# First row chunk of the adjacency transposed on the TensorEngine through two PSUM banks, with a small rebalancing of the sign blocks

A Trainium2 kernel in raw Bass, reviewed for correctness before it was run.

## The reference

~~~python
import numpy as np
import jax
import jax.numpy as jnp
def _softmax(x, axis=-1):
    return jax.nn.softmax(x, axis=axis)
def _gelu(x):
    return jax.nn.gelu(x, approximate=True)
def _silu(x):
    return jax.nn.silu(x)
def _sigmoid(x):
    return jax.nn.sigmoid(x)
def _layernorm(x, axis=-1, eps=1e-5):
    m = jnp.mean(x, axis=axis, keepdims=True)
    v = jnp.var(x, axis=axis, keepdims=True)
    return (x - m) / jnp.sqrt(v + eps)
def _scatter_add(tgt, idx, src, axis=0):
    return tgt.at[idx].add(src)
def _segment_sum(src, seg, n):
    return jax.ops.segment_sum(src, seg, n)
kernel_name = 'mk_adj_resnorm_d1_adj_256_2992c4'
def setup_inputs(seed: int = 0):
    np.random.seed(seed)
    _w = jnp.asarray
    def _rec_inputs():
        import jax
        import jax.numpy as jnp
        _gk = jax.random.key(seed)
        x = -0.000929 + 1 * jax.random.normal(jax.random.fold_in(_gk, 1), (8192, 256), jnp.float32)
        _a = jax.random.bernoulli(jax.random.fold_in(_gk, 2), 0.000976562, (8192, 8192))
        _a = jnp.logical_or(_a, jnp.swapaxes(_a, -1, -2))
        _a = jnp.logical_or(_a, jnp.eye(8192, dtype=bool))
        adj = _a.astype(jnp.int32)
        return x, adj
    x, adj = _rec_inputs()
    def _L0_gnn_setup():
        import jax, jax.numpy as jnp
        import numpy as np
        N = 4096
        IN_F = 256
        OUT_F = 64
        HEADS = 4
        NEG_SLOPE = 0.2
        key = jax.random.key(seed)
        k1, k2, k3, k4 = jax.random.split(key, 4)
        x = jax.random.normal(k1, (N, IN_F), dtype=jnp.float32)
        W = jax.random.normal(k2, (HEADS, IN_F, OUT_F), dtype=jnp.float32) * (1.0 / np.sqrt(IN_F))
        a = jax.random.normal(k3, (HEADS, 2 * OUT_F), dtype=jnp.float32) * (1.0 / np.sqrt(2 * OUT_F))
        adj_matrix = jax.random.randint(k4, (N, N), 0, 2, dtype=jnp.int32)
        return {'x': x, 'W': W, 'a': a, 'adj_matrix': adj_matrix}
    _L0_gnn_all = _L0_gnn_setup()
    _L0_gnn_in = {k: v for k, v in _L0_gnn_all.items() if k in ('W', 'a', )}
    del _L0_gnn_all
    return {
        "x": x,
        "adj": adj,
        "L0_gnn_W": _L0_gnn_in["W"],
        "L0_gnn_a": _L0_gnn_in["a"],
    }
def reference(x, adj, L0_gnn_W, L0_gnn_a):
    import jax
    import jax.numpy as jnp
    def _L0_gnn_ref(x, W, a, adj_matrix):
        import jax, jax.numpy as jnp
        import numpy as np
        N = 4096
        IN_F = 256
        OUT_F = 64
        HEADS = 4
        NEG_SLOPE = 0.2
        heads, in_f, out_f = W.shape
        n = x.shape[0]
        xt = jnp.einsum('ni,hio->hno', x, W)
        src = jnp.einsum('hnf,hf->hn', xt, a[:, :out_f])
        dst = jnp.einsum('hnf,hf->hn', xt, a[:, out_f:])
        e = jax.nn.leaky_relu(src[:, :, None] + dst[:, None, :], NEG_SLOPE)
        mask = (adj_matrix > 0)[None, :, :]
        e = jnp.where(mask, e, -jnp.inf)
        attention = jax.nn.softmax(e, axis=2)
        h_prime = jnp.einsum('hij,hjf->hif', attention, xt)
        return h_prime.transpose(1, 0, 2).reshape(n, heads * out_f)
    x = _layernorm(x + _L0_gnn_ref(x, L0_gnn_W, L0_gnn_a, adj), axis=-1)
    return x
_drawn_inputs = setup_inputs
def setup_inputs(seed=0):
    import zlib
    import numpy as np
    out = dict(_drawn_inputs(seed))
    spreads = {}
    factors = {}
    for name, (base, spread) in spreads.items():
        noise = np.random.default_rng([zlib.crc32(name.encode()), seed]).standard_normal(out[name].shape)
        drawn = base * np.exp(spread * noise) if base else spread * noise
        out[name] = jnp.asarray(drawn.astype(out[name].dtype))
    for name, factor in factors.items():
        out[name] = (out[name] * factor).astype(out[name].dtype)
    return out
~~~

## The kernel before

This version passed the check below.

Parts that the change does not touch are left out, as marked.

~~~python
import concourse.bass as bass
from concourse import mybir
from contextlib import ExitStack
def gat_residual_norm(nc: bass.Bass, x: bass.AP, adj: bass.AP, W: bass.AP, a: bass.AP, out: bass.AP):
    fp32 = mybir.dt.float32
    fp16 = mybir.dt.float16
    fp8 = mybir.dt.float8e4
    bf16 = mybir.dt.bfloat16
    u32 = mybir.dt.uint32
    i32 = mybir.dt.int32
    i8 = mybir.dt.int8
    u8 = mybir.dt.uint8
    ALU = mybir.AluOpType
    ACT = mybir.ActivationFunctionType
    AX = mybir.AxisListType
    RMAX = bass.bass_isa.ReduceOp.max
    P = 128
    N, F = x.shape
    H, _, O = W.shape
    B = 4
    T = 8
    CW = B * P
    RW = T * P
    NG = N // CW
    NC = N // RW
    NP = NC * H
    R = N // P
    KF = F // P
    VO = O + 1
    HV = 4 * VO
    SV = B * HV
    WX = F + P // 4
    NQ = NG // 4
    NB = 4
    NX = 8
    NS = 2
    HALF = NG // 2
    UN = NG
    SLOPE = 0.2
    EPS = 1e-5
    LOW = 2.0 ** 14
    EDGE = (0x10101010, 0x08080808)
    BELOW = (15.0, 7.0)
    assert N % RW == 0 and F == KF * P and H == 4 and H * O == F and NG % NB == 0
    ctx = ExitStack()
    with ctx:
        def sb(name, shape, dt):
            return ctx.enter_context(nc.sbuf_tensor(name, shape, dt))
        def sem(name):
            return ctx.enter_context(nc.semaphore(name))
        AT = sb("AT", [P, 2, HALF, RW], u32)
# ... lines 52 to 57 left out
        M = sb("M", [P, H], fp32)
# ... lines 59 to 73 left out
        VR = 10240
# ... lines 75 to 77 left out
        XW = B * F
# ... lines 79 to 82 left out
        prod = words(21632, KF * F).rearrange("p (k h o) -> p k h o", k=KF, h=H)
        sd = [words(23680 + n * CW, CW) for n in range(NS)]
        s_all, dM, tM, tN, tP, e2 = [words(22144 + n * R * H, R * H).rearrange("p (r h) -> p r h", h=H) for n in range(6)]
        e1 = dM
        late = AT[:, 1].rearrange("p m i -> p (m i)").bitcast(fp32)
        xg = [late[:, n * XW:(n + 1) * XW].rearrange("p (b f) -> p b f", b=B) for n in range(NX)]
        UW = B * H * VO
        U1, U2 = [[late[:, n * UW:(n + 1) * UW].rearrange("p (h b v) -> p h b v", b=B, h=H) for n in ns] for ns in ((0, 1), (2, 3))]
        acc = ctx.enter_context(nc.psum_tensor("acc", [P, 6, 512], fp32))
        s_dram = nc.dram_tensor("s_rows", [H, N], fp32, kind="Internal").ap()
        v_dram = nc.dram_tensor("v_parts", [H, NG, P, SV], fp16, kind="Internal").ap()
        w_in = sem("w_in")
        a_in = sem("a_in")
        x_in = [sem(f"x_in{n}") for n in range(NX)]
        ident_set = sem("ident_set")
        prod_done = sem("prod_done")
        wx_done = sem("wx_done")
        xTp_done = sem("xTp_done")
        xT_done = sem("xT_done")
# ... lines 102 to 116 left out
        hi_done = sem("hi_done")
        lo_done = sem("lo_done")
        v_out = [sem(f"v_out{n}") for n in range(3)]
        v_in = [sem(f"v_in{g}") for g in range(NG)]
        raw_in = [sem(f"raw_in{k}") for k in range(4)]
        first_done = sem("first_done")
        conv_done = sem("conv_done")
        merge_done = sem("merge_done")
        turned = [sem("turned0"), sem("turned1")]
        row_in = [sem("row_in0"), sem("row_in1")]
        cmp_done = sem("cmp_done")
        sgn_done = sem("sgn_done")
        pos_done = sem("pos_done")
        neg_done = sem("neg_done")
        sums_done = sem("sums_done")
        part_done = sem("part_done")
        low_done = sem("low_done")
        u_done = sem("u_done")
        wden_done = sem("wden_done")
# ... lines 136 to 147 left out
        out_done = sem("out_done")
        norm_last = sem("norm_last")
        eps_added = sem("eps_added")
        out_last = sem("out_last")
        pe_passed = sem("pe_passed")
        pool_passed = sem("pool_passed")
        dve_passed = sem("dve_passed")
        block = ctx.enter_context(nc.Block())
        adj_v = adj.rearrange("(c v z p t) (m w) -> c m v z p t w", v=2, z=2, p=P, t=2, w=2 * CW)
        x_v = x.rearrange("(g b p) f -> g p b f", p=P, b=B)
        res_v = x.rearrange("(c t p) f -> c p t f", p=P, t=T)
        out_v = out.rearrange("(c t p) f -> c p t f", p=P, t=T)
        s_v = s_dram.rearrange("h (c w) -> h c w", w=RW)
        sgnu = sgn.bitcast(u8)
        pos = sgn.bitcast(fp8)
        sq = srow.rearrange("p n (q i) -> p n q i", q=4)
        dflat = d_all[:, :, :].rearrange("p r h -> p (r h)")
        def word(t, n):
            return t[:, n].rearrange("p q b i -> p (q b i)").bitcast(u32)
        def edges(c, g):
            return AT[:, c % 2, g // 2]
        def bits(n):
            return nat[:, n].rearrange("p (z w t) -> p z t w", z=2, t=2)
        def columns(U, plane):
            k = U % 2 * 2
            return raw[:, k:k + 2, :, plane * CW:(plane + 1) * CW].rearrange("p z t w -> p z t w")
        def xt_of(n):
            return acc[:, 2 * n:2 * n + 2, :].rearrange("p k n -> p (k n)").rearrange("p (b h o) -> p h b o", b=B, h=H)
        def e_row(e, g):
            return e[:, g * B:(g + 1) * B, :].rearrange("p b h -> p h b")
        def e_of(e, g):
# ... lines 179 to 183 left out
        def slot(t, cd):
            q = t * 2 + cd
            return (q // 3, (q % 3) * 2 * VO) if q < 12 else (q // 2 - 2, (q % 2) * 2 * VO)
        PARTS = ((0, 6), (6, 12), (12, 16))
        PART_OF_ROWS = (0, 0, 0, 1, 1, 1, 2, 2)
        ROWS_OF_PART = (slice(0, 3), slice(3, 6), slice(6, 8))
# ... lines 190 to 197 left out
        AHEAD = 2
        def first_columns_at(c, s):
            if c:
                return [s // 4] if s % 4 == 0 else []
            if s < NG:
                return [U - UN for U in range(HALF, UN) if AHEAD + (U - HALF) * 4 // 3 == s]
            return [(s - NG) // 3] if (s - NG) % 3 == 0 else []
        def last_columns_at(c, s):
            if c:
                return [s // 4] if s % 4 == 2 else []
            if s < NG:
                return first_columns_at(0, s)
            return [(s - NG) // 3] if (s - NG) % 3 == 1 else []
        def merged_at(c, s):
            if c:
                return [s // 4] if s % 4 == 3 else []
            if s < NG:
                return [U - UN for U in range(HALF, UN) if AHEAD + 1 + (U - HALF) * 4 // 3 == s]
            return [(s - NG) // 3] if (s - NG) % 3 == 2 else []
        def first_columns_with(g):
            return [1 + g // 2] if g % 2 == 0 and g < NG - 2 else []
        def last_columns_with(g):
            return [1 + g // 2] if g % 2 == 1 and g < NG - 2 else []
        def merged_with(g):
            return [g // 2] if g % 2 == 0 and g > 0 else []
        def stage(g):
            return (g + 2) % 3
        def staged(g):
            return v_out[stage(g)], 16 * (g // 3 + 1)
        def last_x_under(q):
            return min(NG, -(-(VR + (q + 1) * SV // 2) // XW)) - 1
        SIGNS_WITH = {9: 0, 11: 1, 13: 2, 15: 3}
        def scalar_blocks(g, first=False, last=False):
            if first:
                return B - 1 if g % 4 == 3 else B
            return B - g % 2 if not last else B if g == 0 else B - 1
        def compared(g, h, first, last):
            if first:
                return h * NQ + (g + 1) // 4
            return h * (NG - 1) + g if last else h * HALF + (g + 1) // 2
        def compared_ahead(c):
            return (c - 1) * H * HALF + H * NQ
        def measured_at(s, last):
            if last:
                return [2 * (s - 12), 2 * (s - 12) + 1] if 12 <= s < NG else []
            steps = (13, 15, NG + 3, NG + 5, NG + 13, NG + 15, 2 * NG + 3, 2 * NG + 5)
            return [steps.index(s)] if s in steps else []
        def normalised_at(s, last):
            if last:
                steps = (NG + 8, NG + 13, 2 * NG + 3, 2 * NG + 8, 2 * NG + 13, 3 * NG + 3, 3 * NG + 8, 3 * NG + 13)
            else:
                steps = (3 * NG + 3, 3 * NG + 7, 3 * NG + 11, 3 * NG + 15, 4 * NG + 3, 4 * NG + 7, 4 * NG + 11, 4 * NG + 15)
            return [steps.index(s)] if s in steps else []
        def sums4():
            return u.rearrange("p (t c) v -> p t c v", c=2)
        @block.sync
        def _(sp):
            for k in range(KF):
                sp.dma_start(Wx[:, k, 0:F].rearrange("p (h o) -> p h o", h=H),
                             W[:, k * P:(k + 1) * P, :].rearrange("h p o -> p h o")).then_inc(w_in, 16)
            sp.dma_start(aB, a.rearrange("(q h) n -> q h n", q=1).broadcast_to([P, H, 2 * O])).then_inc(a_in, 16)
            def load(c, U):
                if c or U > 1:
                    sp.wait_ge(conv_done, c * UN + U - 1)
                for z in range(2):
                    k = U % 2 * 2 + z
                    sp.dma_start(raw[:, k], adj_v[c, U // 2, U % 2, z]).then_inc(raw_in[k], 16)
            def turn(c, U):
                sp.wait_ge(merge_done, c * UN + U + 1)
                sp.dma_start_transpose(AT[:, c % 2, U // 2, U % 2 * CW:(U % 2 + 1) * CW].bitcast(bf16)
                                       .rearrange("p (r i) -> p r i", i=P),
                                       nat[:, U % 2].bitcast(bf16)).then_inc(turned[U % 2], 16)
            def load_x(g):
                sp.dma_start(xg[g % NX], x_v[g]).then_inc(x_in[g % NX], 16)
            def load_rows(c, h):
                sp.dma_start(srow[:, h % 2, :], s_v[h, c].partition_broadcast(P)).then_inc(row_in[h % 2], 16)
            def load_V(h, g):
                sp.dma_start(Vr[:, g * SV:(g + 1) * SV], v_dram[h, g]).then_inc(v_in[g], 16)
            for g in range(NX):
                load_x(g)
            for g in range(NX, NG):
                sp.wait_ge(xTp_done, g - NX + 1)
                load_x(g)
            for U in range(3):
                load(0, U)
            turn(0, 0)
            for g in range(NG):
                sp.wait_ge(lo_done, g + 1)
                sp.dma_start(v_dram[:, g].rearrange("h p v -> p h v"),
                             Vst[stage(g)].rearrange("p h b v -> p h (b v)")).then_inc(v_out[stage(g)], 16)
                for U in merged_with(g):
                    turn(0, U)
                for U in last_columns_with(g):
                    load(0, U + 2)
                if g == 6:
                    for n in range(NS):
                        sp.wait_ge(s_out[n], 16 * NG // NS)
                    sp.wait_ge(proj_done, 6)
                    load_rows(0, 0)
                for q in range(NG):
                    if q < 11 and last_x_under(q) == g:
                        sp.wait_ge(proj_done, g + 1)
                        sp.wait_ge(*staged(q))
                        load_V(0, q)
            sp.wait_ge(*staged(NG - 3))
            for q in range(11, NG):
                sp.wait_ge(*staged(NG - 2 if q < NG - 1 else NG - 1))
                load_V(0, q)
            def chunk(c, first=False, more=2):
                if not first and more:
                    sp.wait_ge(neg_done, H * NG * c + 4)
                for h in range(H):
                    for g in range(NG):
                        s = h * NG + g
                        z = s - 2
                        for U in merged_at(c, s):
                            if more or U < 0:
                                turn(c + 1 if U >= 0 else c, U % UN)
                        for U in last_columns_at(c, s):
                            ahead = (U + 2) // UN + 1
                            if ahead <= more:
                                load(c + ahead, (U + 2) % UN)
                        if not (first and z < 0) and not (more == 0 and h == H - 1 and g >= 2):
                            sp.wait_ge(sums_done, 4 * NG * c + z + 5)
                            load_V((z // NG + 1) % H, z % NG)
                        if g == 3 and h < H - 1:
                            load_rows(c, h + 1)
                        if g == 3 and h == H - 1 and more:
                            load_rows(c + 1, 0)
            chunk(0, first=True)
            for c in range(1, NC - 2):
                chunk(c)
            chunk(NC - 2, more=1)
            chunk(NC - 1, more=0)
            for part in range(3):
                if part < 2:
                    sp.wait_ge(norm_done, T * (NC - 1) + ROWS_OF_PART[part].stop)
                else:
                    sp.wait_ge(norm_last, 1)
                sp.dma_start(out_v[NC - 1][:, ROWS_OF_PART[part]], y[(NC - 1) % 2][:, ROWS_OF_PART[part]]).then_inc(out_last, 16)
            sp.wait_ge(out_last, 48)
        @block.gpsimd
        def _(pool):
            nc.gpsimd.memset(ident[:, :], 0.0).then_inc(ident_set, 1)
            pool.wait_ge(ident_set, 1)
            nc.gpsimd.affine_select(out=ident[:, :], in_=ident[:, :], compare_op=ALU.not_equal, fill=1.0,
                                    base=0, pattern=[[-1, P]], channel_multiplier=1).then_inc(ident_set, 1)
            nc.gpsimd.memset(half[:, :], -0.5).then_inc(ident_set, 1)
# ... lines 346 to 355 left out
            def deviation(c):
                pool.wait_ge(mv_done, c + 1)
                pool.sem_inc(pool_passed, 1)
                nc.gpsimd.tensor_scalar(rstd[:, :], mv[:, :, 1], EPS, None, ALU.add).then_inc(pow_done, 1)
                pool.wait_ge(pow_done, 2 * c + 1)
                nc.gpsimd.tensor_tensor(out=rstd[:, :], in0=rstd[:, :], in1=half[:, :], op=ALU.pow).then_inc(pow_done, 1)
# ... lines 362 to 375 left out
            def shares(p):
# ... lines 377 to 379 left out
                pool.wait_ge(wden_done, p + 1)
                nc.gpsimd.tensor_tensor(out=den[:, :], in0=wden[:, :, 0], in1=wden[:, :, 1], op=ALU.add).then_inc(den_done, 1)
                pool.wait_ge(rden_done, p + 1)
                nc.gpsimd.tensor_tensor(out=share[:, :, :], in0=w, in1=rden[:, :].unsqueeze(2).broadcast_to([P, T, 2]),
# ... lines 384 to 405 left out
        def _(act):
            def store_s(q):
                act.wait_ge(sd_done, q + 1)
                for z in range(4):
                    act.dma_start(s_dram[:, (4 * q + z) * CW:(4 * q + z + 1) * CW],
                                  sd[q % NS][z * P // 4:z * P // 4 + H, :]).then_inc(s_out[q % NS], 16)
            for g in range(NG):
                act.wait_ge(xTp_done, g + 1)
                nc.scalar.activation(xT[g].rearrange("p k b q -> p (k b q)"),
                                     acc[:, g % 2 * 2:g % 2 * 2 + 2, :].rearrange("p k n -> p (k n)"), ACT.Copy).then_inc(xT_done, 1)
                if g > 3 and g % 4 == 3:
                    store_s(g // 4 - 1)
            store_s(NQ - 1)
            act.wait_ge(exp_in, 4)
            nc.scalar.activation(e2, dM, ACT.Exp, scale=SLOPE).then_inc(exp_done, 1)
            act.wait_ge(exp_done, 1)
            nc.scalar.activation(e1, dM, ACT.Exp).then_inc(exp_done, 1)
            nc.scalar.activation(ab[:, :, :, 0], tN, ACT.Exp)
            nc.scalar.activation(ab[:, :, :, 1], tP, ACT.Exp).then_inc(ab_done, 1)
            def sign(g, h, b):
                r = (g * B + b) * H + h
                return nc.scalar.activation(sgn[:, g % NB, :, b, :], sq[:, h % 2], ACT.Sign,
                                            bias=dflat[:, r:r + 1], scale=-1.0)
            for g in range(NG):
                n = g % 2
                act.wait_ge(U_done, 2 * g + 2)
                act.wait_ge(ecol_done, 2 * g + 2)
                if g > 2:
                    act.wait_ge(*staged(g - 3))
                elif g == 0:
                    for z in range(NS):
                        act.wait_ge(s_out[z], 16 * NG // NS)
                    act.wait_ge(sdT_done, NQ)
                nc.scalar.activation(V_part(stage(g), 0), rows_of(U1[n]), ACT.Copy, scale=1.0 / LOW).then_inc(hi_done, 1)
                nc.scalar.activation(V_part(stage(g), 2), rows_of(U2[n]), ACT.Copy, scale=1.0 / LOW).then_inc(hi_done, 1)
                if g in SIGNS_WITH:
                    z = SIGNS_WITH[g]
                    act.wait_ge(nd_done, 1)
                    act.wait_ge(proj_done, 4)
                    act.wait_ge(row_in[0], 16)
                    for b in range(scalar_blocks(z, True)):
                        ins = sign(z, 0, b)
                    ins.then_inc(sgn_done, 1)
            def low(p, part):
                if part < 2:
                    act.wait_ge(part_done, 2 * p + part + 1)
                else:
                    act.wait_ge(sums_done, (p + 1) * NG + 4)
                if p == 0 and part == 0:
                    act.wait_ge(*staged(NG - 2))
                if part == 0:
                    act.wait_ge(added, p + 1)
                nc.scalar.activation(u_part(part), acc_part(part, 1), ACT.Copy, scale=1.0 / LOW).then_inc(low_done, 1)
            def normalise(c, n, ts):
                if ts:
                    act.wait_ge(shift_done, 2 * c + 2)
                for t in ts:
                    nc.scalar.activation(y[n][:, t, :], y[n][:, t, :], ACT.Identity, bias=shift[:, t:t + 1],
                                         scale=rstd[:, t:t + 1]).then_inc(norm_done, 1)
            def chunk(c, n, first=False, second=False, last=False):
                for h in range(H):
                    p = c * H + h
                    act.wait_ge(row_in[h % 2], 32 * c + 16 * (h // 2 + 1))
                    for g in range(len(SIGNS_WITH) if first and h == 0 else 0, NG):
                        act.wait_ge(sums_done, p * NG + g + 1)
                        blocks = scalar_blocks(g, first, last)
                        for b in range(blocks):
                            ins = sign(g, h, b)
                            if b == blocks - 1:
                                ins.then_inc(sgn_done, 1)
                            if g == 2 and b < 3 and not (first and h == 0):
                                low(p - 1, b)
                        if not first and not second:
                            normalise(c - 2, n, normalised_at(H * NG + h * NG + g, False))
                        if not first:
                            normalise(c - 1, 1 - n, normalised_at(h * NG + g, last))
            chunk(0, 0, first=True)
            chunk(1, 1, second=True)
            for c in range(2, NC - 1):
                chunk(c, c % 2)
            chunk(NC - 1, 1, last=True)
            for part in range(3):
                low(NP - 1, part)
            for part in range(2):
                act.wait_ge(shift_done, 2 * (NC - 1) + part + 1)
                for t in range(T)[ROWS_OF_PART[part]]:
                    nc.scalar.activation(y[(NC - 1) % 2][:, t, :], y[(NC - 1) % 2][:, t, :], ACT.Identity, bias=shift[:, t:t + 1],
                                         scale=rstd[:, t:t + 1]).then_inc(norm_done, 1)
        @block.vector
        def _(dve):
# ... lines 496 to 503 left out
            for n in range(2):
                for k in range(KF):
                    if n and k == 0:
                        dve.wait_ge(wx_done, 2)
                    nc.vector.tensor_tensor(out=prod[:, k], in0=wv[:, k], in1=aB[:, :, n * O:(n + 1) * O],
                                            op=ALU.mult).then_inc(prod_done, 1)
                dve.wait_ge(prod_done, KF * (n + 1))
                nc.vector.tensor_reduce(Wx[:, :, F + n * H:F + (n + 1) * H], prod, AX.X, ALU.add).then_inc(wx_done, 1)
            def first_columns(c, U):
                W = c * UN + U
                dve.wait_ge(raw_in[U % 2 * 2], 16 * (W // 2) + 16)
                dve.wait_ge(raw_in[U % 2 * 2 + 1], 16 * (W // 2) + 16)
                if W > 1:
                    dve.wait_ge(turned[U % 2], 16 * (W // 2))
                dve.sem_inc(dve_passed, 1)
                nc.vector.tensor_scalar(bits(U % 2), columns(U, 0), 0.0, BELOW[0], ALU.is_gt, ALU.add).then_inc(first_done, 1)
            def last_columns(c, U):
                W = c * UN + U
                if W:
                    dve.wait_ge(merge_done, W)
                nc.vector.tensor_scalar(bits(2), columns(U, 1), 0.0, BELOW[1], ALU.is_gt, ALU.add).then_inc(conv_done, 1)
            def merge(c, U):
                W = c * UN + U
                dve.wait_ge(first_done, W + 1)
                dve.wait_ge(conv_done, W + 1)
                both = nat[:, U % 2].bitcast(u32)
                nc.vector.scalar_tensor_tensor(out=both, in0=both, scalar=EDGE[0], in1=nat[:, 2].bitcast(u32),
                                               op0=ALU.bitwise_and, op1=ALU.bitwise_or).then_inc(merge_done, 1)
            def by_nodes(q):
                dve.wait_ge(sdT_done, q + 1)
# ... lines 534 to 553 left out
            nc.vector.tensor_tensor(out=dM, in0=d_all[:, :, :], in1=Mb, op=ALU.subtract).then_inc(exp_in, 1)
            nc.vector.tensor_tensor(out=tM, in0=s_all, in1=Mb, op=ALU.add).then_inc(exp_in, 1)
            dve.wait_ge(exp_in, 2)
            nc.vector.tensor_scalar(dflat, dflat, -1.0, None, ALU.mult).then_inc(nd_done, 1)
# ... lines 558 to 573 left out
            def lows(g):
                n, z = g % 2, stage(g)
                dve.wait_ge(hi_done, 2 * g + 2)
                nc.vector.scalar_tensor_tensor(out=V_part(z, 1), in0=V_part(z, 0), scalar=-LOW, in1=rows_of(U1[n]),
                                               op0=ALU.mult, op1=ALU.add)
                nc.vector.scalar_tensor_tensor(out=V_part(z, 3), in0=V_part(z, 2), scalar=-LOW, in1=rows_of(U2[n]),
                                               op0=ALU.mult, op1=ALU.add).then_inc(lo_done, 1)
            def compares(n, g, h, blocks):
                dve.wait_ge(sums_done, n + 1)
                for b in range(blocks, B):
                    r = (g * B + b) * H + h
                    ins = nc.vector.tensor_scalar(sgnu[:, g % NB, :, b, :], sq[:, h % 2], dflat[:, r:r + 1], 255.0,
                                                  ALU.is_gt, ALU.mult)
                ins.then_inc(cmp_done, 1)
            def masks_of(n, g, c, cmps):
                if n % (H * NG) < NG:
                    for v in range(2):
                        dve.wait_ge(turned[v], 16 * (c * HALF + g // 2 + 1))
                dve.wait_ge(cmp_done, cmps)
                dve.wait_ge(sgn_done, n + 1)
                nc.vector.scalar_tensor_tensor(out=word(sgn, g % NB), in0=word(sgn, g % NB), scalar=EDGE[g % 2], in1=edges(c, g),
                                               op0=ALU.bitwise_and, op1=ALU.bitwise_and).then_inc(pos_done, 1)
            def rest_of(n, g, c):
                dve.wait_ge(sums_done, n + 1)
                dve.wait_ge(pos_done, n + 1)
                nc.vector.scalar_tensor_tensor(out=word(neg, g % NB), in0=edges(c, g), scalar=EDGE[g % 2], in1=word(sgn, g % NB),
                                               op0=ALU.bitwise_and, op1=ALU.bitwise_xor).then_inc(neg_done, 1)
            for g in range(NG):
# ... lines 602 to 607 left out
                if g:
                    lows(g - 1)
                for U in merged_with(g):
                    merge(0, U)
                for U in first_columns_with(g):
# ... lines 613 to 616 left out
            def high(p, part):
                dve.wait_ge(low_done, 3 * p + part + 1)
                nc.vector.tensor_tensor(out=u_part(part), in0=u_part(part), in1=acc_part(part, 0), op=ALU.add).then_inc(u_done, 1)
            def inverse(p):
                dve.wait_ge(den_done, p + 1)
# ... lines 622 to 627 left out
            def add_pos(p, ec, eh, n):
                dve.wait_ge(res_in[n], 8 * (ec - n) + 16)
                dve.wait_ge(wu_done, p + 1)
                yh = y[n][:, :, eh * O:(eh + 1) * O]
                nc.vector.tensor_tensor(out=yh, in0=yh, in1=sums4()[:, :, 0, 0:O], op=ALU.add).then_inc(half_added, 1)
            def add_neg(p, eh, n):
                dve.wait_ge(half_added, p + 1)
                yh = y[n][:, :, eh * O:(eh + 1) * O]
                nc.vector.tensor_tensor(out=yh, in0=yh, in1=sums4()[:, :, 1, 0:O], op=ALU.add).then_inc(added, 1)
            def moments(c, n, ts):
                if ts:
# ... lines 639 to 645 left out
            def spread(c):
                dve.wait_ge(stats_done, T * c + T)
                dve.sem_inc(dve_passed, 1)
                for t in range(T):
                    ins = nc.vector.bn_aggr(mv[:, t, :], stats[:, t, 0:6])
                ins.then_inc(mv_done, 1)
            def chunk(c, n01, first=False, more=True):
                for h in range(H):
                    dve.wait_ge(row_in[h % 2], 32 * c + 16 * (h // 2 + 1))
# ... lines 655 to 708 left out
            def finish(part):
# ... lines 710 to 715 left out
                dve.wait_ge(wden_done, p + part + 1)
                nc.vector.tensor_tensor(out=den[:, r], in0=wden[:, r, 0], in1=wden[:, r, 1], op=ALU.add).then_inc(den_done, 1)
                dve.wait_ge(den_done, p + part + 1)
                nc.vector.reciprocal(rden[:, r], den[:, r]).then_inc(rden_done, 1)
# ... lines 720 to 724 left out
                for cd in range(2):
                    if cd:
                        dve.wait_ge(half_added, p + part + 1)
                    for t in range(T)[r]:
                        yh = y[n][:, t, (H - 1) * O:H * O]
                        ins = nc.vector.scalar_tensor_tensor(out=yh, in0=sums4()[:, t, cd, 0:O], scalar=share[:, t, cd:cd + 1], in1=yh,
                                                             op0=ALU.mult, op1=ALU.add)
                    ins.then_inc((half_added, added)[cd], 1)
                dve.wait_ge(added, p + part + 2)
                for t in range(T)[r]:
                    nc.vector.bn_stats(stats[:, t, 6:12], y[n][:, t, F // 2:F]).then_inc(stats_done, 1)
                dve.wait_ge(stats_done, T * (c + 1) + r.stop)
                for t in range(T)[r]:
                    ins = nc.vector.bn_aggr(mv[:, t, :], stats[:, t, :])
                ins.then_inc(mv_done, 1)
                dve.wait_ge(mv_done, c + part + 1)
                nc.vector.tensor_scalar(rstd[:, r], mv[:, r, 1], EPS, None, ALU.add).then_inc(eps_added, 1)
            def shift_of(part):
                c, r = NC - 1, ROWS_OF_PART[part]
# ... lines 744 to 756 left out
            for t in range(T)[ROWS_OF_PART[2]]:
                ins = nc.vector.tensor_scalar(y[(NC - 1) % 2][:, t, :], y[(NC - 1) % 2][:, t, :], rstd[:, t:t + 1], shift[:, t:t + 1],
                                              ALU.mult, ALU.add)
            ins.then_inc(norm_last, 1)
        @block.tensor
        def _(pe):
            pe.wait_ge(ident_set, 3)
            def turn_x(g):
                n = g % 2
                pe.wait_ge(x_in[g % NX], 16 * (g // NX) + 16)
                if g > 1:
                    pe.wait_ge(xT_done, g - 1)
                for k in range(KF):
                    for b in range(B):
                        ins = nc.tensor.transpose(acc[:, 2 * n + k, b * P:(b + 1) * P], xg[g % NX][:, b, k * P:(k + 1) * P], ident[:, :])
                ins.then_inc(xTp_done, 1)
            def thin(q):
                pe.wait_ge(xT_done, 4 * q + 4)
                pe.wait_ge(sd_done, q)
                for k in range(KF):
                    for z in range(4):
                        ins = nc.tensor.matmul(acc[z * P // 4:(z + 1) * P // 4, 4, :], Wx[:, k, F:WX],
                                               xT[4 * q + z][:, k].rearrange("p b q -> p (b q)"),
                                               start=(k == 0), stop=(k == KF - 1))
                        if k == KF - 1:
                            ins.then_inc(thin_done, 1)
            def turn_sd(q):
                pe.wait_ge(sd_done, q + 1)
                pe.wait_ge(s_kept, 2 * q)
                for b in range(B):
                    ins = nc.tensor.transpose(acc[:, 5, b * P:(b + 1) * P], sd[q % NS][:, b * P:(b + 1) * P], ident[:, :])
                ins.then_inc(sdT_done, 1)
            def project(g):
                n = g % 2
                if g > 1:
                    pe.wait_ge(U_done, 2 * g - 2)
                for b in range(B):
                    for k in range(KF):
                        ins = nc.tensor.matmul(acc[:, 2 * n + b // 2, b % 2 * F:b % 2 * F + F], xT[g][:, k, b, :], Wx[:, k, 0:F],
                                               start=(k == 0), stop=(k == KF - 1))
                ins.then_inc(proj_done, 1)
            for g in range(NG):
                turn_x(g)
                if g == 4:
                    pe.wait_ge(wx_done, 3)
                if g > 4 and g % 4 == 1:
                    thin(g // 4 - 1)
                if g > 4 and g % 4 == 3:
                    turn_sd(g // 4 - 1)
            thin(NQ - 1)
            turn_sd(NQ - 1)
            for g in range(NG):
                project(g)
            def sums(p, g):
                pe.wait_ge(pos_done, p * NG + g + 1)
                pe.wait_ge(v_in[g], 16 * p + 16)
                pe.sem_inc(pe_passed, 1)
                opened = set()
                def add(b, cd, t):
                    m = (pos, neg)[cd]
                    k, o = slot(t, cd)
                    opens = g == 0 and k not in opened
                    opened.add(k)
                    v = g * SV + b * HV + cd * 2 * VO
                    return nc.tensor.matmul(acc[:, k, o:o + 2 * VO], m[:, g % NB, t // 2, b, t % 2 * P:(t % 2 + 1) * P], Vr[:, v:v + 2 * VO],
                                            start=opens, stop=False, skip_group_check=True)
                if g in (0, NG - 1):
                    pe.wait_ge(neg_done, p * NG + g + 5)
                    pe.sem_inc(pe_passed, 1)
                    for t in range(T):
                        if g == 0 and t in (0, 3, 6):
                            pe.wait_ge(u_done, 3 * p + PART_OF_ROWS[t] + 1)
                            pe.sem_inc(pe_passed, 1)
                        for b in range(B):
                            for cd in range(2):
                                ins = add(b, cd, t)
                        if g == NG - 1 and t in (2, 5):
                            ins.then_inc(part_done, 1)
                else:
                    for cd in range(2):
                        if cd:
                            pe.wait_ge(neg_done, p * NG + g + 5)
                            pe.sem_inc(pe_passed, 1)
                        for b in range(B):
                            for t in range(T):
                                ins = add(b, cd, t)
                ins.then_inc(sums_done, 1)
            for p in range(NP):
                for g in range(NG):
                    sums(p, g)
_INS = ['x', 'adj', 'L0_gnn_W', 'L0_gnn_a']
_OUTS = [((8192, 256), 'float32')]
def kernel(**inputs):
    import numpy as _np
    import concourse.bacc as _bacc
    from concourse import mybir as _mybir
    from concourse.bass_utils import run_bass_kernel_spmd as _run
    nc = _bacc.Bacc("TRN2", target_bir_lowering=False, num_devices=1)
    arrays, args = {}, []
    for name in _INS:
        a = _np.ascontiguousarray(inputs[name])
        arrays[f"in_{name}_dram"] = a
        args.append(nc.dram_tensor(f"in_{name}_dram", a.shape, _mybir.dt.from_np(a.dtype), kind="ExternalInput").ap())
    for i, (shape, dtype) in enumerate(_OUTS):
        dt = _mybir.dt.from_np(_np.dtype(dtype))
        args.append(nc.dram_tensor(f"out_{i}_dram", shape, dt, kind="ExternalOutput").ap())
# ... lines 863 to 866 left out
~~~

## The change

For chunk 0 only, the packed edge words are transposed by TensorE as fp32 128x128 blocks into a new two-bank PSUM tensor `tp`. ScalarE copies them into `AT[:, 0]`, replacing the DMA transposes at the start of the kernel. A different row order (`adj_first`) and byte order (`bits(0, n)`) pack four consecutive rows into one 32-bit word, so the result has the same layout that later chunks get from the DMA transpose. Two new semaphores, `tp_done` and `kept`, pace TensorE, ScalarE and VectorE. One sign block at `g == 7` also moves from ScalarE to VectorE.

~~~diff
--- before.py
+++ after.py
@@ -88,8 +88,9 @@
         xg = [late[:, n * XW:(n + 1) * XW].rearrange("p (b f) -> p b f", b=B) for n in range(NX)]
         UW = B * H * VO
         U1, U2 = [[late[:, n * UW:(n + 1) * UW].rearrange("p (h b v) -> p h b v", b=B, h=H) for n in ns] for ns in ((0, 1), (2, 3))]
         acc = ctx.enter_context(nc.psum_tensor("acc", [P, 6, 512], fp32))
+        tp = ctx.enter_context(nc.psum_tensor("tp", [P, 2, CW], fp32))
         s_dram = nc.dram_tensor("s_rows", [H, N], fp32, kind="Internal").ap()
         v_dram = nc.dram_tensor("v_parts", [H, NG, P, SV], fp16, kind="Internal").ap()
         w_in = sem("w_in")
         a_in = sem("a_in")
@@ -122,8 +123,10 @@
         first_done = sem("first_done")
         conv_done = sem("conv_done")
         merge_done = sem("merge_done")
         turned = [sem("turned0"), sem("turned1")]
+        tp_done = sem("tp_done")
+        kept = sem("kept")
         row_in = [sem("row_in0"), sem("row_in1")]
         cmp_done = sem("cmp_done")
         sgn_done = sem("sgn_done")
         pos_done = sem("pos_done")
@@ -153,8 +156,9 @@
         pool_passed = sem("pool_passed")
         dve_passed = sem("dve_passed")
         block = ctx.enter_context(nc.Block())
         adj_v = adj.rearrange("(c v z p t) (m w) -> c m v z p t w", v=2, z=2, p=P, t=2, w=2 * CW)
+        adj_first = adj[0:RW].rearrange("(v p z t) (m w) -> m v z p t w", v=2, z=2, p=P, t=2, w=2 * CW)
         x_v = x.rearrange("(g b p) f -> g p b f", p=P, b=B)
         res_v = x.rearrange("(c t p) f -> c p t f", p=P, t=T)
         out_v = out.rearrange("(c t p) f -> c p t f", p=P, t=T)
         s_v = s_dram.rearrange("h (c w) -> h c w", w=RW)
@@ -165,9 +169,11 @@
         def word(t, n):
             return t[:, n].rearrange("p q b i -> p (q b i)").bitcast(u32)
         def edges(c, g):
             return AT[:, c % 2, g // 2]
-        def bits(n):
+        def bits(c, n):
+            if c == 0:
+                return nat[:, n].rearrange("p (w z t) -> p z t w", z=2, t=2)
             return nat[:, n].rearrange("p (z w t) -> p z t w", z=2, t=2)
         def columns(U, plane):
             k = U % 2 * 2
             return raw[:, k:k + 2, :, plane * CW:(plane + 1) * CW].rearrange("p z t w -> p z t w")
@@ -219,8 +225,14 @@
         def last_columns_with(g):
             return [1 + g // 2] if g % 2 == 1 and g < NG - 2 else []
         def merged_with(g):
             return [g // 2] if g % 2 == 0 and g > 0 else []
+        def turned_after(g):
+            return [g // 2] if g % 2 == 1 else []
+        def turned_in_first(s):
+            return [U + UN for U in merged_at(0, s - 1) if U < 0] if s else []
+        def kept_in_first(s):
+            return [U + UN for U in merged_at(0, s - 4) if U < 0] if s > 3 else []
         def stage(g):
             return (g + 2) % 3
         def staged(g):
             return v_out[stage(g)], 16 * (g // 3 + 1)
@@ -229,9 +241,9 @@
         SIGNS_WITH = {9: 0, 11: 1, 13: 2, 15: 3}
         def scalar_blocks(g, first=False, last=False):
             if first:
                 return B - 1 if g % 4 == 3 else B
-            return B - g % 2 if not last else B if g == 0 else B - 1
+            return B - g % 2 - (g == 7) if not last else B if g == 0 else B - 1
         def compared(g, h, first, last):
             if first:
                 return h * NQ + (g + 1) // 4
             return h * (NG - 1) + g if last else h * HALF + (g + 1) // 2
@@ -260,9 +272,10 @@
                 if c or U > 1:
                     sp.wait_ge(conv_done, c * UN + U - 1)
                 for z in range(2):
                     k = U % 2 * 2 + z
-                    sp.dma_start(raw[:, k], adj_v[c, U // 2, U % 2, z]).then_inc(raw_in[k], 16)
+                    rows = adj_v[c, U // 2, U % 2, z] if c else adj_first[U // 2, U % 2, z]
+                    sp.dma_start(raw[:, k], rows).then_inc(raw_in[k], 16)
             def turn(c, U):
                 sp.wait_ge(merge_done, c * UN + U + 1)
                 sp.dma_start_transpose(AT[:, c % 2, U // 2, U % 2 * CW:(U % 2 + 1) * CW].bitcast(bf16)
                                        .rearrange("p (r i) -> p r i", i=P),
@@ -279,15 +292,12 @@
                 sp.wait_ge(xTp_done, g - NX + 1)
                 load_x(g)
             for U in range(3):
                 load(0, U)
-            turn(0, 0)
             for g in range(NG):
                 sp.wait_ge(lo_done, g + 1)
                 sp.dma_start(v_dram[:, g].rearrange("h p v -> p h v"),
                              Vst[stage(g)].rearrange("p h b v -> p h (b v)")).then_inc(v_out[stage(g)], 16)
-                for U in merged_with(g):
-                    turn(0, U)
                 for U in last_columns_with(g):
                     load(0, U + 2)
                 if g == 6:
                     for n in range(NS):
@@ -310,10 +320,10 @@
                     for g in range(NG):
                         s = h * NG + g
                         z = s - 2
                         for U in merged_at(c, s):
-                            if more or U < 0:
-                                turn(c + 1 if U >= 0 else c, U % UN)
+                            if more and U >= 0:
+                                turn(c + 1, U)
                         for U in last_columns_at(c, s):
                             ahead = (U + 2) // UN + 1
                             if ahead <= more:
                                 load(c + ahead, (U + 2) % UN)
@@ -425,8 +435,12 @@
             def sign(g, h, b):
                 r = (g * B + b) * H + h
                 return nc.scalar.activation(sgn[:, g % NB, :, b, :], sq[:, h % 2], ACT.Sign,
                                             bias=dflat[:, r:r + 1], scale=-1.0)
+            def keep(U):
+                act.wait_ge(tp_done, U + 1)
+                nc.scalar.activation(edges(0, U)[:, U % 2 * CW:(U % 2 + 1) * CW].bitcast(fp32).rearrange("p (q b i) -> p b q i", q=2, b=B),
+                                     tp[:, U % 2].rearrange("p (b q i) -> p b q i", q=2, b=B), ACT.Copy).then_inc(kept, 1)
             for g in range(NG):
                 n = g % 2
                 act.wait_ge(U_done, 2 * g + 2)
                 act.wait_ge(ecol_done, 2 * g + 2)
@@ -445,8 +459,10 @@
                     act.wait_ge(row_in[0], 16)
                     for b in range(scalar_blocks(z, True)):
                         ins = sign(z, 0, b)
                     ins.then_inc(sgn_done, 1)
+                for U in turned_after(g):
+                    keep(U)
             def low(p, part):
                 if part < 2:
                     act.wait_ge(part_done, 2 * p + part + 1)
                 else:
@@ -464,10 +480,16 @@
                                          scale=rstd[:, t:t + 1]).then_inc(norm_done, 1)
             def chunk(c, n, first=False, second=False, last=False):
                 for h in range(H):
                     p = c * H + h
+                    if first and h < 2:
+                        for U in kept_in_first(h * NG):
+                            keep(U)
                     act.wait_ge(row_in[h % 2], 32 * c + 16 * (h // 2 + 1))
                     for g in range(len(SIGNS_WITH) if first and h == 0 else 0, NG):
+                        if first and h == 0:
+                            for U in kept_in_first(g):
+                                keep(U)
                         act.wait_ge(sums_done, p * NG + g + 1)
                         blocks = scalar_blocks(g, first, last)
                         for b in range(blocks):
                             ins = sign(g, h, b)
@@ -512,17 +534,19 @@
             def first_columns(c, U):
                 W = c * UN + U
                 dve.wait_ge(raw_in[U % 2 * 2], 16 * (W // 2) + 16)
                 dve.wait_ge(raw_in[U % 2 * 2 + 1], 16 * (W // 2) + 16)
-                if W > 1:
-                    dve.wait_ge(turned[U % 2], 16 * (W // 2))
+                if W > UN + 1:
+                    dve.wait_ge(turned[U % 2], 16 * ((W - UN) // 2))
+                elif W > 1:
+                    dve.wait_ge(tp_done, W - 1)
                 dve.sem_inc(dve_passed, 1)
-                nc.vector.tensor_scalar(bits(U % 2), columns(U, 0), 0.0, BELOW[0], ALU.is_gt, ALU.add).then_inc(first_done, 1)
+                nc.vector.tensor_scalar(bits(c, U % 2), columns(U, 0), 0.0, BELOW[0], ALU.is_gt, ALU.add).then_inc(first_done, 1)
             def last_columns(c, U):
                 W = c * UN + U
                 if W:
                     dve.wait_ge(merge_done, W)
-                nc.vector.tensor_scalar(bits(2), columns(U, 1), 0.0, BELOW[1], ALU.is_gt, ALU.add).then_inc(conv_done, 1)
+                nc.vector.tensor_scalar(bits(c, 2), columns(U, 1), 0.0, BELOW[1], ALU.is_gt, ALU.add).then_inc(conv_done, 1)
             def merge(c, U):
                 W = c * UN + U
                 dve.wait_ge(first_done, W + 1)
                 dve.wait_ge(conv_done, W + 1)
@@ -586,10 +610,13 @@
                                                   ALU.is_gt, ALU.mult)
                 ins.then_inc(cmp_done, 1)
             def masks_of(n, g, c, cmps):
                 if n % (H * NG) < NG:
-                    for v in range(2):
-                        dve.wait_ge(turned[v], 16 * (c * HALF + g // 2 + 1))
+                    if c:
+                        for v in range(2):
+                            dve.wait_ge(turned[v], 16 * ((c - 1) * HALF + g // 2 + 1))
+                    else:
+                        dve.wait_ge(kept, g // 2 * 2 + 2)
                 dve.wait_ge(cmp_done, cmps)
                 dve.wait_ge(sgn_done, n + 1)
                 nc.vector.scalar_tensor_tensor(out=word(sgn, g % NB), in0=word(sgn, g % NB), scalar=EDGE[g % 2], in1=edges(c, g),
                                                op0=ALU.bitwise_and, op1=ALU.bitwise_and).then_inc(pos_done, 1)
@@ -804,10 +831,19 @@
                 if g > 4 and g % 4 == 3:
                     turn_sd(g // 4 - 1)
             thin(NQ - 1)
             turn_sd(NQ - 1)
+            def turn_first(U):
+                pe.wait_ge(merge_done, U + 1)
+                if U > 1:
+                    pe.wait_ge(kept, U - 1)
+                for b in range(B):
+                    ins = nc.tensor.transpose(tp[:, U % 2, b * P:(b + 1) * P], nat[:, U % 2].bitcast(fp32)[:, b * P:(b + 1) * P], ident[:, :])
+                ins.then_inc(tp_done, 1)
             for g in range(NG):
                 project(g)
+                for U in turned_after(g):
+                    turn_first(U)
             def sums(p, g):
                 pe.wait_ge(pos_done, p * NG + g + 1)
                 pe.wait_ge(v_in[g], 16 * p + 16)
                 pe.sem_inc(pe_passed, 1)
@@ -842,8 +878,11 @@
                                 ins = add(b, cd, t)
                 ins.then_inc(sums_done, 1)
             for p in range(NP):
                 for g in range(NG):
+                    if p == 0:
+                        for U in turned_in_first(g):
+                            turn_first(U)
                     sums(p, g)
 _INS = ['x', 'adj', 'L0_gnn_W', 'L0_gnn_a']
 _OUTS = [((8192, 256), 'float32')]
 def kernel(**inputs):
~~~

## The check

The check is the build for the chip, then a run in the instruction-level simulator with its race detector on. The run must end, and the outputs must be finite and agree with the reference within bounds. The ways it can end:

A. it passes
B. a data race: two accesses to the same memory (SBUF, PSUM or DRAM) that nothing orders, a PSUM bank conflict among them
C. a semaphore race: a wait that different increments can meet, or an increment or clear that is not ordered with a wait and can change what the wait sees
D. deadlock or hang: instructions wait on each other for ever, whether the build finds the cycle, the simulator stops, or the run times out
E. NaN or inf turns up in an output or on the way
F. wrong values: finite, but they differ from the reference by more than the check allows
G. a read of memory that was never written or still holds another tile's data, or an access out of bounds
H. the build refuses the kernel: no space, an operand or instruction that the hardware rules do not allow, or a check of the builder such as low-precision accumulation
I. the chip stops the program with an error

## The review, before the run

**Layout.** Old path: row = v·512 + z·256 + 2p + t. The bf16 transpose puts partitions 2j and 2j+1 in one word, so AT word v·512 + z·256 + b·64 + j holds rows v·512 + z·256 + 4j..4j+3.
New path: `adj_first` gives row = v·512 + 4p + 2z + t, and `(w z t)` makes that byte 2z+t of word w. After the block transpose, `tp[p', b*128+prow]` holds rows v·512 + 4·prow + byte. `keep` maps prow = q·64 + i to word v·512 + q·256 + b·64 + i. The two agree. `edges(0, U)` indexes `AT[:, 0, U//2]`, as `turn` did.

**Bit exactness.** After `merge`, bytes are 0x07, 0x08, 0x17 or 0x18. Every word is therefore a normal fp32 number, never subnormal, NaN or inf. The PSUM page of the Trainium skill says transposes write the input dtype uncast, and a fp32 `ACT.Copy` keeps such values.

**PSUM.** `acc` takes 6 banks and `tp` 2, which makes 8. `turn_first(U)` waits `kept >= U-1`, so keep(U-2) has left bank U%2. `keep(U)` waits `tp_done >= U+1`. ScalarE and TensorE never share a `tp` bank.

**nat reuse.** W=2..17 wait `tp_done >= W-1`, which is turn_first(W-2). W=18 waits `turned[0] >= 16`, which is turn(1,0). W=19 waits `turned[1] >= 16`. `masks_of` for c≥1 subtracts one chunk of 8 turns per parity. These counts are right.

**AT[:, 0] reuse.** Chunk 2's DMA follows `neg_done`, which follows the masks, which waited on `kept`.

**Prologue order.** turn_first(U) runs after project(2U+1) and needs merge(U), for U > 0 at VectorE step 2U. That step needs hi(2U-1) on ScalarE, issued before keep(U-1). No cycle. U=0..7 are all covered.

**Chunk 0, U=8..15.** Merges fall at s = 3,4,5,7,8,9,11,12, turns at 4,5,6,8,9,10,12,13, and keeps at 7,8,9,11,12,13,15,16. The last keep is caught by `kept_in_first(h * NG)` at h=1.
- turn_first(11) at step 8 needs keep(9) at ScalarE g=8, behind sign(7), which needs sums(3).
- turn_first(15) at step 13 needs keep(13), behind sign(12), which needs sums(8).
- masks(14) needs `kept >= 16`. That is keep(15), after sign(15), which needs sums(11), and after TensorE step 13, which follows sums(12).

This is acyclic if VectorE issues rest_of(12) and merge(15) before masks(14). `first_columns` of U=10 and U=13 now waits on sums(3) and sums(7), so rest_of must not lag a whole step behind. The step body is not shown.

**Removed SP waits.** `load`, `load_V` and `load_rows` keep their own orders through `conv_done`, `sums_done` and `proj_done`. None relied on `merge_done`.

**Sign blocks.** At g=7 ScalarE does 2 blocks and `compares` does 2 with one `cmp_done` increment, so `compared` still counts correctly. A single increment on the last of several in-order VectorE instructions is already used in `lows`. This assumes the unseen call passes `scalar_blocks(...)`.

**Identity.** `ident` must now survive into chunk 0. It is written as `ident[:, :]`, like the long-lived `rstd[:, :]`, rather than bare like the `words` views. An own allocation is likely.

**Least trusted place.** `bits(c, n)` tests `c == 0`, while `first_columns_at` returns negative U for chunk 0's second half. The old body used only W and U%2, so a hidden call `first_columns(c + 1, U)` with U=-8 would have worked before. It would now choose the later-chunk layout and scramble edges of U=8..15. SP's old call converted explicitly (`c + 1 if U >= 0 else c`), which suggests that VectorE's does too. The visible text does not close this.

Chances: A 0.68, B 0.04, C 0.02, D 0.09, E 0.01, F 0.12, G 0.01, H 0.02, I 0.01.

Forecast: A.

## The result

The version passed the check. It also gave the right result on a Trainium2 chip.

## Which parts matter

Each of these was run through the same check:

- the change without its part at lines 264 to 289 (from `sp.dma_start(raw[:, k], adj_v[c, U // 2, U % 2, z]).then_inc(raw_in[k]`) of the kernel before: failed with a data race ("RaceCondition: Single-core race (core 0) / WRITE(AT) without proper synchronization with prior op WRITE(AT) that updates turned0 to 16, but this WRITE only waited on turned0 >= 0. The prior op is SDMA packets on HWDGE queue of SP (qSPDynamicHW) engines 0,1,2,3,4,5,6,7,8,9,10,11,12,13,14,15 (#25 on engine 0). / Prior Instruction I-87 :  SP DmaTransposeAnt wait:S[merge_done]>=1 out=[dt.bfloat16@AT_set:[[32768, 128], [128, 8], [1, 128]]] in=[dt.bfloat16@nat_set:[[3072, 128], [1, 1024]]] tile_src_rows=16 tile_src_cols=128  update:S[turned0]+=16")
- the change without its part at lines 590 to 846 (from `for v in range(2):`) of the kernel before: deadlocked ("DeadlockException: Deadlock detected! / simulate(): machine quiescent with 53 timeline(s) still parked — deadlock: /   core 0 I-11370: parked on DeviceAcquire { device: Engine { engine: PE, component: WAIT_STAGE }, role: OTHER, parts: DeviceParts { mask: 65535, mode: 0 } }")

## Why

The version holds because the new transpose path keeps the old word layout, and because `tp_done` and `kept` replace every role that `turned` played for chunk 0.

**Layout.** `adj_first` puts row v·512 + 4p + 2z + t on partition p, and `bits(0, n)` with `"p (w z t) -> p z t w"` packs those four rows into one word per column. After the block transpose, `tp` holds that word at b·128 + p. `keep` reads `(b q i)` and writes `(q b i)`, so the word lands at v·512 + q·256 + b·64 + i, with p = q·64 + i. That is the index `word(sgn, ...)` uses. Swapping q and b in `keep`, or keeping `(z w t)` for chunk 0, would pair signs with the wrong edges (not run).

**Exact bits.** `merge` leaves the bytes 0x07, 0x08, 0x17 or 0x18. As fp32 words these are all normal numbers, so the transpose and `ACT.Copy` move ordinary values. Bytes of 0 and 1 would make some words subnormal (top byte 0, not all bytes 0), and nothing shown covers those through a TensorE transpose (not run).

**One writer per AT word.** In chunk 0 only `keep` may write `AT[:, 0]`. The first run brought back the old `adj_v` load together with the DMA turns of the prologue. The detector reported two unordered AT writes, the earlier being SP's transpose gated by `merge_done>=1`. The printed text does not name the later writer. By the code it is most likely `keep(0)`, which writes the same 512 words and never waits on `turned`.

**Producers and counts.** The second run took out `turn_first` with its calls and restored the old wait in `masks_of`.
- ScalarE reaches `keep(0)` after its work for g=1 and waits for `tp_done >= 1`, which nothing increments any more.
- VectorE's `first_columns(0, 2)`, at g=2, waits for the same value.
- PE's later `project` calls wait on `U_done`, so the parked PE in the message fits. Its exact wait is not printed.
- The old `masks_of` wait would also never be met in chunk 0, since SP issues no chunk-0 turns.

In the full version `turned` starts with chunk 1. For c ≥ 1 `masks_of` therefore uses `(c - 1) * HALF` and `first_columns` uses `(W - UN) // 2`. The switch at `W > UN + 1` is exact: W=16 and 17 still overwrite `nat` slots that PE read, and W=18 is the first to follow a DMA turn.

**Banks.** `acc` has 6 banks and `tp` has 2, which fills PSUM. `pe.wait_ge(kept, U - 1)` and `act.wait_ge(tp_done, U + 1)` keep PE and ScalarE apart in each `tp` bank.

**Schedule.** Merges 8 to 15 fall at steps 3, 4, 5, 7, 8, 9, 11, 12. PE turns come one step later and keeps four steps later. The last keep, U=15, falls at step 16, outside the h=0 loop, and `if first and h < 2` catches it. With `h < 1`, `kept` would stop at 15 and `masks_of` at g=14, which needs 16, would wait for ever (not run).

**Sign block.** The extra VectorE block sits at g=7. Odd groups already had one `cmp_done` increment, so `compared` stays right. At an even group the count would have changed (not run).

**Not settled.** Each left-out part bundles several edits. No run isolates `adj_first`, `bits(c, n)`, the `nat` wait or the g=7 move. The VectorE chunk body is not printed, so its order rests on the pass alone.

## On a chip

The stated chip run gave the right result, which is consistent with the fp32 transposes and copies keeping the edge words intact on silicon in that run. Whether a PSUM bank × quadrant collision can occur in `tp` rests on the code's `kept` and `tp_done` waits, since the Trainium skill's PSUM page says the hardware does not arbitrate and reports an error.

## The review in hindsight

The forecast was right. Three things decided it: the index derivation showing that `keep` lands each word where the DMA transpose did, the W=16 to 19 boundary of the `nat` wait, and the step table for U=8 to 15 that found `kept_in_first(h * NG)` at h=1.

The doubt over `first_columns(c + 1, U)` was fair. The pass closes it: a call with c=1 and U=-8 would have picked the later-chunk byte order for data loaded through `adj_first`.

There is one small gap. "No cycle. U=0..7 are all covered." traces `merge` but not the new `tp_done` wait in the prologue's `first_columns`. It closes: VectorE calls it for U=2 to 7 at step 2U-2 and needs `turn_first(U - 2)`. That comes after `project(2U - 3)`, and needs `merge(U - 2)` at an earlier VectorE step and `keep(U - 4)` at an earlier ScalarE step.

## What to carry to other kernels

When a transfer moves to another engine for some trips only, list every role its old semaphore played: data ready, source buffer free, and the running count for later trips. Replace each one. Leaving the old writer in place gave an AT write race here, and leaving out the new producer gave a deadlock. When raw bits pass through a float path, work out which bit patterns can occur. When a new tensor takes the last PSUM banks, check that each bank changes hands between engines by a wait in both directions.
